# A change to a kernel

A Trainium2 kernel in raw Bass. Each change is traced through the code before it is run; then its result is given, and at the end why.

## The inputs

The reference program's inputs, by name, type and shape:

~~~text
x: float32 [2, 1024, 256]
cond_1024: float32 [2, 256]
L0_cond_ln1_w: float32 [256]
L0_cond_ln1_b: float32 [256]
L0_cond_ln2_w: float32 [256]
L0_cond_ln2_b: float32 [256]
L0_cond_wq: float32 [256, 256]
L0_cond_bq: float32 [256]
L0_cond_wk: float32 [256, 256]
L0_cond_bk: float32 [256]
L0_cond_wv: float32 [256, 256]
L0_cond_bv: float32 [256]
L0_cond_wo: float32 [256, 256]
L0_cond_bo: float32 [256]
L0_cond_wt_attn: float32 [256, 512]
L0_cond_bt_attn: float32 [512]
L0_cond_wt_ffn: float32 [256, 512]
L0_cond_bt_ffn: float32 [512]
L0_cond_w1: float32 [256, 1024]
L0_cond_b1: float32 [1024]
L0_cond_w2: float32 [1024, 256]
L0_cond_b2: float32 [256]
~~~

## The kernel

This version passes the check below. Parts that the changes do not touch are left out, as marked.

~~~python
from contextlib import ExitStack
import concourse.bass as bass
from concourse import mybir
F32 = mybir.dt.float32
F32R = mybir.dt.float32r
ACT = mybir.ActivationFunctionType
ALU = mybir.AluOpType
AX_X = mybir.AxisListType.X
P = 128
EPS = 1e-5
TERMS = [(0, 0), (0, 1), (1, 0)]
LN_W, LN_B, BT, COND, BQ, BK, B1, B2, BV = (0, 12), (2, 14), (4, 16), 8, 20, 22, 24, 32, 34
NFIRST, NCOLS = 12, 36
def layer_program(nc, x, cond, ln1_w, ln1_b, ln2_w, ln2_b, wq, bq, wk, bk, wv, bv, wo, bo,
                  wt_attn, bt_attn, wt_ffn, bt_ffn, w1, b1, w2, b2, out):
    B, S, D = x.shape
    F = w1.shape[1]
    H = 16
    HD = D // H
    DC = D // P
    FC = F // P
    NT = B * S // P
    TB = S // P
    VW = HD + 1
    KS = len(TERMS) * HD
    ROWS = 64
    TG = B * S // 512
    PAIRS = B * H // 2
    PER_BLOCK = PAIRS // (B * DC)
    SLOTS = 4
    STEPS = PAIRS * TB
    LEAD = 13
    AHEAD = 2
    PROBS = AHEAD + 1
    FULLS = 3
    SCORE_ORDER = (1, 0, 3, 2)
    M_ORDER = (0, 1, 2, 3)
    W_AT = 4
    SCALE = float(HD) ** -0.5
    assert (D, F, S, B, HD) == (256, 1024, 1024, 2, 16)
    x_tiles = x.rearrange("b (t p) d -> p (b t) d", p=P)
    out_tiles = out.rearrange("b (t p) d -> p (b t) d", p=P)
    with ExitStack() as ctx:
        def sb(name, shape, dt):
            return ctx.enter_context(nc.sbuf_tensor(name, shape, dt))
        def sem(name):
            return ctx.enter_context(nc.semaphore(name))
        x_sb = sb("x_sb", [P, NT, D], F32)
        attn0 = sb("attn0", [P, TB, D], F32)
# ... lines 50 to 66 left out
        bo_all = sb("bo_all", [P, D], F32)
        ident = sb("ident", [P, P], F32)
        t_mod = sb("t_mod", [P, 8, B], F32)
        mod_one = sb("mod_one", [P, 2, DC, B], F32)
        mod_mul = sb("mod_mul", [P, 2, DC, B], F32)
        mod_add = sb("mod_add", [P, 2, DC, B], F32)
        bn = sb("bn", [P, NT, 6], F32)
        mean_var = sb("mean_var", [P, NT, 2], F32)
        eps_col = sb("eps_col", [P, 1], F32)
        std = sb("std", [P, NT + 1], F32)
        rstd = sb("rstd", [P, NT], F32)
        minus_half = sb("minus_half", [P, TB], F32)
        neg_half = sb("neg_half", [P, 2, 2, 2 * TB], F32)
        neg_max = sb("neg_max", [P, 2, 2 * TB], F32R)
        neg_max_t = sb("neg_max_t", [2 * TB, 2, P], F32R)
        rsum = sb("rsum", [P, 2 * TB], F32)
        with ExitStack() as first_use:
            def sb1(name, shape, dt):
                return first_use.enter_context(nc.sbuf_tensor(name, shape, dt))
            w1_sb = sb1("w1_sb", [P, DC, F], F32)
            w2_sb = sb1("w2_sb", [P, FC, D], F32)
            probs = sb1("probs", [P, PROBS, 4, 512], F32)
            parts = sb1("parts", [P, 4, S], F32R)
        xn2_of_0 = sb("xn2_of_0", [P, 2, DC, S], F32R)
        xn2_of_1 = sb("xn2_of_1", [P, 2, DC, S], F32R)
# ... lines 92 to 102 left out
        psum = ctx.enter_context(nc.psum_tensor("psum", [P, 8, 512], F32))
        PV_BANK = 7
        first_rows_in, other_rows_in = sem("first_rows_in"), sem("other_rows_in")
        wt_in = [sem("wt_attn_in"), sem("wt_ffn_in")]
        x_in = [sem(f"x_in{tg}") for tg in range(TG)]
        wqk_in, wv_in, wo_in, bo_in, w12_in = sem("wqk_in"), sem("wv_in"), sem("wo_in"), sem("bo_in"), sem("w12_in")
        ident_made, ones_made, v_ones_made, zeros_made = (
            sem("ident_made"), sem("ones_made"), sem("v_ones_made"), sem("zeros_made"))
        cols_psum, cols_ready = sem("cols_psum"), sem("cols_ready")
        mod_psum, mod_step = sem("mod_psum"), sem("mod_step")
        stats_step, var_ready, std_ready, rstd_ready = (
            sem("stats_step"), sem("var_ready"), sem("std_ready"), sem("rstd_ready"))
        xhat_ready = sem("xhat_ready")
        act_psum, act_done = sem("act_psum"), sem("act_done")
        dve_psum, dve_done = sem("dve_psum"), sem("dve_done")
        hid_psum, hid_full_ready = sem("hid_psum"), sem("hid_full_ready")
        smax_psum, smax_read = sem("smax_psum"), sem("smax_read")
        full_high, full_split = sem("full_high"), sem("full_split")
        stack_in = [sem(f"stack_in{s}") for s in range(SLOTS)]
        neg_ready = sem("neg_ready")
        max_row_in = [sem(f"max_row_in{i}") for i in range(2)]
        pv_step, out_t_ready = sem("pv_step"), sem("out_t_ready")
        rsum_ready = sem("rsum_ready")
        bo_added, w_high_made, w_split = sem("bo_added"), sem("w_high_made"), sem("w_split")
        stats2_step, var2_ready, std2_ready, rstd2_ready = (
            sem("stats2_step"), sem("var2_ready"), sem("std2_ready"), sem("rstd2_ready"))
        minus_half_made = sem("minus_half_made")
        xhat2_ready = sem("xhat2_ready")
        hid_high_ready, hid_ready = sem("hid_high_ready"), sem("hid_ready")
        out_stored = sem("out_stored")
        PIECES = {"T": 1, "Q": 2, "K": 2, "V": 2, "turn": 1, "out": 1, "A": 1, "O": 2, "N": 1, "H": 1,
                  "Y": FC, "Z": 1}
        ON_VECTOR = ("turn", "out", "O", "Z")
        def pieces(*items):
            return [item + (i,) for item in items for i in range(PIECES[item[0]])]
        def block_items(k):
            return [(side, k, tgl) for tgl in range(2) for side in "QK"]
        head_work = (pieces(("T", 0, 0), ("T", 0, 1)) + pieces(*block_items(0)[:2]) +
                     pieces(("T", 1, 0), ("T", 1, 1)) + pieces(*block_items(0)[2:]) +
                     pieces(("V", 0, 0), ("V", 0, 1), ("V", 1, 0)))
        side_work = {s: [] for s in range(-LEAD, STEPS)}
        def spread(first, per_step, work):
            for i, piece in enumerate(work):
                side_work[first + i // per_step].append(piece)
        for p in range(PAIRS):
            spread(TB * (p + 1) - LEAD, 1, pieces(("turn", p, 0)))
            if p + 1 < PAIRS:
                spread(TB * (p + 1), 1, pieces(("out", p, 0)))
        spread(-LEAD, 2, pieces(("V", 1, 1), *block_items(1)))
        spread(-LEAD + 5, 2, pieces(*[("T", tg, c) for tg in (2, 3) for c in range(DC)]))
        spread(-LEAD + 7, 2, pieces(*[("V", tg, pr) for tg in (2, 3) for pr in range(2)]))
        spread(32, 1, pieces(*block_items(2)))
        spread(64, 1, pieces(*block_items(3)))
# ... lines 156 to 159 left out
        MOMENTS = (76, 77, 78, 79, 82, 83, 84, 85)
        early_hidden = [("H", 0, f) for f in range(3)]
        for f in range(3):
            spread(STEPS - LEAD + 1 + 2 * f, 1, pieces(early_hidden[f]))
        def hidden(tg, *chunks):
            return pieces(*[("H", tg, f) for f in chunks])
        def outputs(tg, *chunks):
            return [("Y", tg, c, f) for f in chunks for c in range(DC)]
        tail_work = (pieces(("out", PAIRS - 1, 0)) + hidden(0, 3) + pieces(("A", 2, 1), ("A", 3, 1)) +
                     hidden(0, 4) + pieces(("O", 2, 0), ("O", 2, 1)) + hidden(0, 5) +
                     pieces(("O", 3, 0), ("O", 3, 1)) + hidden(0, 6, 7) + outputs(0, 0, 1, 2, 3, 4, 5) +
                     pieces(*[("N", tg, c) for tg in (2, 3) for c in range(DC)]) + outputs(0, 6, 7))
        for tg in range(1, TG):
            tail_work += (hidden(tg, 0, 1) + pieces(("Z", tg - 1, 0), ("Z", tg - 1, 1)) +
                          hidden(tg, *range(2, FC)) + outputs(tg, *range(FC)))
        tail_work += pieces(("Z", TG - 1, 0), ("Z", TG - 1, 1))
        bank, before, place = {}, {}, {}
        order = {"scalar": [], "vector": [], "hidden": []}
        HELD, FILL, BACK = 1e6, 0.4, 0.15
        READ = {"M": 0.6, "E": 0.48, "turn": 0.3, "out": 0.8}
        def split_side(s):
            return s < -AHEAD and bool(side_work[s])
        def sequence(s):
            unit, step = s + LEAD, s + AHEAD
            maxima, scores = unit < STEPS, 0 <= step < STEPS
            if s < 0:
                weighing = []
            elif s % TB in (0, TB - 1):
                weighing = [(2, slice(0, 512))]
            else:
                weighing = [(2, slice(0, 256)), (4, slice(256, 512))]
            line = []
            for couple in range(4):
                line += [("PV", queries) for at, queries in weighing if at == couple]
                if couple == W_AT and not split_side(s):
                    line.append("W")
                if couple == 2 and split_side(s):
                    line.append("W0")
                if maxima:
                    line.append(("M", M_ORDER[couple]))
                if scores:
                    line.append(("E", couple))
            line += [("PV", queries) for at, queries in weighing if at == 4]
            if W_AT == 4 or split_side(s):
                line.append("W")
            return line
        def reader(item):
            return "hidden" if item[0] == "H" else "vector" if item[0] in ON_VECTOR or item[0] == "M" else "scalar"
        def plan():
            free, last = {n: 0.0 for n in range(7)}, {n: None for n in range(7)}
            clock = {"pe": 0.0, "scalar": 0.0, "vector": 0.0, "hidden": 0.0}
            def visit(piece, cost):
                item, i = piece[:-1], piece[-1]
                if i == 0:
                    n = min(free, key=lambda m: free[m])
                    clock["pe"] = max(clock["pe"], min(free[n], HELD))
                    bank[item], before[item] = n, last[n]
                    free[n], last[n] = HELD, item
                clock["pe"] += cost
                if i == PIECES.get(item[0], 1) - 1:
                    who = reader(item)
                    if item[0] != "M":
                        place[item] = len(order[who]) + 1
                        order[who].append(item)
                    start = max(clock["pe"] + FILL, clock[who])
                    clock[who] = start + (0.0 if who == "hidden" else READ.get(item[0], 0.6))
                    free[bank[item]] = start + READ.get(item[0], 0.6) + BACK
                    if item in early_hidden:
                        free[bank[item]] += 50.0
            for piece in head_work:
                visit(piece, 0.9)
            for s in range(-LEAD, STEPS):
                unit, step = s + LEAD, s + AHEAD
                for token in sequence(s):
                    if token[0] == "PV":
                        clock["pe"] += 0.1 + token[1].stop / 512.0 * 0.9 - token[1].start / 512.0 * 0.9
                    elif token == "W":
                        for piece in side_work[s][1 if split_side(s) else 0:]:
                            visit(piece, 0.9 if piece[0] in "QKVO" else 0.5)
                    elif token == "W0":
                        for piece in side_work[s][:1]:
                            visit(piece, 0.9)
                    else:
                        kind, couple = token
                        if kind == "M":
                            visit(("M", unit) + divmod(couple, 2) + (0,), 0.13)
                        else:
                            visit(("E", step, SCORE_ORDER[couple], 0), 0.13)
            free[PV_BANK], last[PV_BANK] = clock["pe"] + 1.0, ("pv", PAIRS - 1)
            for piece in tail_work:
                visit(piece, {"H": 1.4, "Y": 0.7}.get(piece[0], 0.6))
        plan()
        def finished(item):
            return {"scalar": act_done, "vector": dve_done, "hidden": hid_full_ready}[reader(item)], place[item]
        def bank_free(item):
            last = before[item]
            if last is None:
                return []
            if last[0] == "M":
                _, unit, side, h = last
                return [(smax_read, 4 * unit + M_ORDER.index(2 * side + h) + 1)]
            if last[0] == "pv":
                return [(out_t_ready, last[1] + 1)]
            return [finished(last)]
        def closed_in(work, who):
            return [piece[:-1] for piece in work
                    if piece[-1] == PIECES[piece[0]] - 1 and reader(piece) == who]
        through_full = [item for item in order["scalar"] if item[0] in "QKN"]
        full_index = {item: i for i, item in enumerate(through_full)}
        def pair_of(p):
            b, c = divmod(p // PER_BLOCK, DC)
            return b, c, 2 * (p % PER_BLOCK)
        def stack_side(p, h, n, side):
            slot = 2 * (p % SLOTS) + side
            return stack[ROWS * h:ROWS * h + n, slot, :]
        def part_tokens(item):
            if item[0] == "N":
                _, tg, c = item
                tokens = slice((tg % 2) * 512, (tg % 2) * 512 + 512)
                return [xn2_of[tg // 2][:, n, c, tokens] for n in range(2)]
            side, _, tgl = item
            return [parts[:, 2 * (side == "K") + n, tgl * 512:(tgl + 1) * 512] for n in range(2)]
        def load_x(engine, tg):
            tiles = slice(4 * tg, 4 * tg + 4)
            engine.dma_start(x_sb[:, tiles, :], x_tiles[:, tiles, :]).then_inc(x_in[tg], 16)
        def load_head(engine, p, h):
            b, c, head = pair_of(p)
            slot, p0 = 2 * (p % SLOTS), HD * (head + h)
            for t, (q_part, k_part) in enumerate(TERMS):
                row = ROWS * h + t * HD
                engine.dma_start(stack[row:row + HD, slot:slot + 2, :].bitcast(F32),
                                 parts[p0:p0 + HD, q_part:3 + k_part:2 + k_part - q_part, :].bitcast(F32)
                                 ).then_inc(stack_in[p % SLOTS], 16)
        def normalise2(engine, t):
            engine.tensor_scalar(xhat2[:, t // 4 % 2, t % 4, :], x_sb[:, t, :], mean_var[:, t, 0:1],
                                 rstd[:, t:t + 1], ALU.subtract, ALU.mult).then_inc(xhat2_ready, 1)
        LOADS = 2 * len(TERMS) * 16
        block = ctx.enter_context(nc.Block())
        @block.sync
        def _(sp):
            def load_rows(rows, at, vec, landed):
                r = vec.rearrange("(r k) -> r k", k=P)
                sp.dma_start(rows[at:at + r.shape[0], :], r).then_inc(landed, 16)
# ... lines 303 to 314 left out
            def store_max(p):
                sp.wait_ge(*finished(("turn", p, 0)))
                for h in range(2):
                    row = ROWS * h + KS
                    sp.dma_start(stack[row:row + 1, 2 * (p % SLOTS), :].bitcast(F32),
                                 neg_max_t[TB * h:TB * h + TB, p % 2, :].bitcast(F32)).then_inc(max_row_in[p % 2], 16)
# ... lines 321 to 355 left out
            def split(item):
                n = full_index[item]
                pool.wait_ge(*finished(item))
                high, low = part_tokens(item)
                nc.gpsimd.tensor_copy(high, full[:, n % FULLS, :]).then_inc(full_high, 1)
                pool.wait_ge(full_high, n + 1)
                nc.gpsimd.tensor_tensor(low, full[:, n % FULLS, :], high, ALU.subtract).then_inc(full_split, 1)
            def split_block(k):
                for p in range(PER_BLOCK * (k - 1), PER_BLOCK * k):
                    pool.wait_ge(stack_in[p % SLOTS], LOADS * (p // SLOTS + 1))
                for item in block_items(k):
                    split(item)
            def add_bo(b):
                pool.wait_ge(bo_in, 16)
                pool.wait_ge(xhat_ready, TB * (b + 1))
                for t in range(TB * b, TB * (b + 1)):
                    nc.gpsimd.tensor_tensor(x_sb[:, t, :], x_sb[:, t, :], bo_all[:, :], ALU.add).then_inc(bo_added, 1)
            def root2(b):
                tiles = slice(b * TB, (b + 1) * TB)
                pool.wait_ge(var2_ready, TB * (b + 1))
                nc.gpsimd.tensor_scalar(std[:, tiles], mean_var[:, tiles, 1], EPS, None, ALU.add).then_inc(std2_ready, 1)
                pool.wait_ge(std2_ready, b + 1)
                pool.wait_ge(minus_half_made, 1)
                nc.gpsimd.tensor_tensor(rstd[:, tiles], std[:, tiles], minus_half[:, :], ALU.pow).then_inc(rstd2_ready, 1)
            def split_weight(i, high, low, w):
                nc.gpsimd.tensor_copy(high[:, :, :], w[:, :, :]).then_inc(w_high_made, 1)
                pool.wait_ge(w_high_made, i + 1)
                nc.gpsimd.tensor_tensor(low[:, :, :], w[:, :, :], high[:, :, :], ALU.subtract).then_inc(w_split, 1)
# ... lines 384 to 403 left out
        def _(pe):
            def zero_sums(times):
                for _ in range(times):
                    nc.tensor.matmul(psum[:, PV_BANK, :], out_t[:, 0:P], out_t[:, :], start=True, stop=True)
# ... lines 408 to 415 left out
            def modulation(which):
                pe.wait_ge(wt_in[which], 16)
                for f in range(4):
                    for c in range(DC):
                        last = nc.tensor.matmul(psum[:, (5, 4)[which], f * B:(f + 1) * B],
                                                wt_sb[:, which, c, f * P:(f + 1) * P],
                                                cols[:, COND + c:COND + c + 3:2],
                                                start=(c == 0), stop=(c == DC - 1))
                last.then_inc(mod_psum, 1)
# ... lines 425 to 428 left out
            def side_piece(kind, *rest):
                item, piece = (kind,) + rest[:-1], rest[-1]
                to = psum[:, bank[item], :]
                if piece == 0:
                    for free in bank_free(item):
                        pe.wait_ge(*free)
                if kind == "T":
                    _, tg, c = item
# ... lines 437 to 441 left out
                elif kind in "QK":
                    _, k, tgl = item
                    b, c = divmod(k, DC)
                    tokens = slice(tgl * 512, (tgl + 1) * 512)
                    if piece == 0:
                        pe.wait_ge(*finished(("T", 2 * b + tgl, DC - 1)))
                        pe.wait_ge(wqk_in, 32)
                    mm = nc.tensor.matmul(to, (wq_sb if kind == "Q" else wk_sb)[:, piece, c * P:(c + 1) * P],
                                          xn_t[:, piece, tokens], start=(piece == 0), stop=(piece == DC - 1))
                    if piece == DC - 1:
                        mm.then_inc(act_psum, 1)
                elif kind == "V":
                    _, tg, pr = item
                    token = ((4 * tg + 2 * pr + piece) % TB) * P
                    if piece == 0:
                        pe.wait_ge(*finished(("T", tg, DC - 1)))
                        pe.wait_ge(wv_in, 16)
                    for k in range(DC):
                        last = nc.tensor.matmul(to[:, piece * D:(piece + 1) * D], xn_t[:, k, token:token + P],
                                                wv_sb[:, k, :], start=(k == 0), stop=(k == DC - 1))
                    if piece == 1:
                        last.then_inc(act_psum, 1)
                elif kind == "turn":
                    _, p, _ = item
                    pe.wait_ge(neg_ready, p + 1)
                    nc.tensor.transpose(to[0:2 * TB, 0:P], neg_max[:, p % 2, :].bitcast(F32),
                                        ident[:, :]).then_inc(dve_psum, 1)
                elif kind == "out":
                    _, p, _ = item
                    pe.wait_ge(out_t_ready, p + 1)
                    for t in range(4):
                        last = nc.tensor.transpose(to[:, t * P:(t + 1) * P], out_t[:, t * P:(t + 1) * P], ident[:, :])
                    last.then_inc(dve_psum, 1)
                elif kind == "A":
                    _, tg, c = item
                    b = tg // 2
                    pe.wait_ge(*finished(("out", PER_BLOCK * (DC * b + c + 1) - 1, 0)))
# ... lines 479 to 520 left out
                else:
# ... lines 522 to 528 left out
                    last.then_inc(dve_psum, 1)
            def three_products(to, w, act, first, last):
                for i, (a, b) in enumerate(((0, 0), (0, 1), (1, 0))):
                    mm = nc.tensor.matmul(to, w[a], act[b], start=first and i == 0, stop=last and i == 2)
                return mm
            def score_max(unit, side, h):
                p, qc = divmod(unit, TB)
                for free in bank_free(("M", unit, side, h)):
                    pe.wait_ge(*free)
                nc.tensor.matmul(psum[:, bank["M", unit, side, h], :],
                                 stack_side(p, h, KS, 0)[:, qc * P:(qc + 1) * P],
                                 stack_side(p, h, KS, 1)[:, side * 512:(side + 1) * 512],
                                 start=True, stop=True).then_inc(smax_psum, 1)
            def score_exp(step, j):
                p, kc = divmod(step, TB)
                half, h = divmod(j, 2)
                for free in bank_free(("E", step, j)):
                    pe.wait_ge(*free)
                queries = stack_side(p, h, KS + 1, 0).rearrange("r (t e q) -> r e t q", e=2, q=P)
                nc.tensor.matmul(psum[:, bank["E", step, j], :],
                                 stack_side(p, h, KS + 1, 1)[:, kc * P:(kc + 1) * P],
                                 queries[:, half, :, :],
                                 start=True, stop=True).then_inc(act_psum, 1)
            def weigh_values(step, queries):
                p, kc = divmod(step, TB)
                b, c, head = pair_of(p)
                pe.wait_ge(act_done, place["E", step, SCORE_ORDER[-1]])
                if kc == 0:
                    if p % (PAIRS // B) == 0:
                        pe.wait_ge(*finished(("V", 2 * b + 1, 1)))
                        pe.wait_ge(v_ones_made, 1)
                    if p:
                        pe.wait_ge(out_t_ready, p)
                for j in range(4):
                    last = nc.tensor.matmul(psum[32 * j:32 * j + VW, PV_BANK, queries],
                                            v_sb[:, b, kc, c * (H // DC) + head + j % 2, :], probs[:, step % PROBS, j, queries],
                                            start=(kc == 0), stop=(kc == TB - 1))
                if queries.stop == 512:
                    last.then_inc(pv_step, 1)
# ... lines 568 to 572 left out
            for s in range(-LEAD, STEPS):
                unit, step = s + LEAD, s + AHEAD
                maxima, scores = unit < STEPS, 0 <= step < STEPS
                if maxima and unit % TB == 0:
                    p = unit // TB
                    pe.wait_ge(stack_in[p % SLOTS], LOADS * (p // SLOTS + 1))
                if scores and step % TB == 0:
                    p = step // TB
                    pe.wait_ge(max_row_in[p % 2], 32 * (p // 2 + 1))
                for token in sequence(s):
                    if token[0] == "PV":
                        weigh_values(s, token[1])
                    elif token == "W":
                        for piece in side_work[s][1 if split_side(s) else 0:]:
                            side_piece(*piece)
                    elif token == "W0":
                        for piece in side_work[s][:1]:
                            side_piece(*piece)
                    else:
                        kind, couple = token
                        if kind == "M":
                            score_max(unit, *divmod(couple, 2))
                        else:
                            score_exp(step, SCORE_ORDER[couple])
            for piece in tail_work:
                side_piece(*piece)
        @block.scalar
        def _(act):
            load_x(act, 0)
            act.dma_start(first_rows[COND:COND + DC * B, :],
                          cond.rearrange("b (c k) -> (b c) k", k=P)).then_inc(first_rows_in, 16)
            act.dma_start(wt_sb[:, 0, :, :], wt_attn.rearrange("(c k) n -> k c n", k=P)).then_inc(wt_in[0], 16)
            def deviation(tg):
                act.wait_ge(var_ready, tg + 1)
                nc.scalar.activation(std[:, 4 * tg:4 * tg + 4], mean_var[:, 4 * tg:4 * tg + 4, 1],
                                     ACT.Sqrt, bias=eps_col[:, 0:1]).then_inc(std_ready, 1)
            def read_bank(item):
                kind, which, part = item
                src = psum[:, bank[item], :]
                act.wait_ge(act_psum, place[item])
                if kind == "T":
                    b, tokens = which // 2, slice((which % 2) * 512, (which % 2) * 512 + 512)
                    nc.scalar.activation(xn_t[:, part, tokens], src, ACT.Identity, bias=mod_add[:, 0, part, b:b + 1],
                                         scale=mod_mul[:, 0, part, b:b + 1]).then_inc(act_done, 1)
                elif kind in "QK":
                    n, col = full_index[item], (BQ if kind == "Q" else BK) + which % DC
                    if n >= FULLS:
                        act.wait_ge(full_split, n - FULLS + 1)
                    nc.scalar.activation(full[:, n % FULLS, :], src, ACT.Identity,
                                         bias=cols[:, col:col + 1]).then_inc(act_done, 1)
                elif kind == "V":
                    b, kc = which // 2, (4 * which + 2 * part) % TB
                    nc.scalar.copy(v_sb[:, b, kc:kc + 2, :, 0:HD],
                                   src.rearrange("p (t h d) -> p t h d", t=2, h=H)).then_inc(act_done, 1)
                elif kind == "A":
                    nc.scalar.activation(attn_t[:, which % 2, part, :], src, ACT.Identity,
                                         bias=cols[:, BV + part:BV + part + 1]).then_inc(act_done, 1)
                elif kind == "N":
                    n, b = full_index[item], which // 2
                    act.wait_ge(full_split, n - FULLS + 1)
                    nc.scalar.activation(full[:, n % FULLS, :], src, ACT.Identity, bias=mod_add[:, 1, part, b:b + 1],
                                         scale=mod_mul[:, 1, part, b:b + 1]).then_inc(act_done, 1)
                elif kind == "Y":
                    if which and part == 0:
                        act.wait_ge(dve_psum, place["Z", which - 1, 1])
                    nc.scalar.activation(mlp_out_t[:, part, :], src, ACT.Identity,
                                         bias=cols[:, B2 + part:B2 + part + 1]).then_inc(act_done, 1)
            def exponentials(step, j):
                act.wait_ge(act_psum, place["E", step, j])
                nc.scalar.activation(probs[:, step % PROBS, j, :], psum[:, bank["E", step, j], :], ACT.Exp,
                                     scale=SCALE).then_inc(act_done, 1)
            def gelu(tg, f):
                n = tg * FC + f
                act.wait_ge(hid_psum, n + 1)
                if n >= 4:
                    act.wait_ge(hid_ready, n - 3)
                nc.scalar.activation(hid_full[:, n % 4, :], psum[:, bank["H", tg, f], :], ACT.Gelu,
                                     bias=cols[:, B1 + f:B1 + f + 1]).then_inc(hid_full_ready, 1)
            deviation(0)
# ... lines 652 to 657 left out
                    deviation(2)
                    deviation(3)
                    nc.scalar.activation(std[:, NT:NT + 1], eps_col[:, 0:1], ACT.Exp)
                    act.wait_ge(ones_made, 2)
                    act.wait_ge(full_split, 4)
                    load_head(act, 0, 1)
                read_bank(item)
            for s in range(-LEAD, STEPS):
                step = s + AHEAD
                if 0 <= step < STEPS:
                    if step >= PROBS:
                        act.wait_ge(pv_step, step - PROBS + 1)
                    for j in SCORE_ORDER[:2]:
                        exponentials(step, j)
                if s >= 0 and s % TB == TB - 1:
                    p = s // TB
                    act.wait_ge(pv_step, s + 1)
                    if p:
                        act.wait_ge(dve_psum, place["out", p - 1, 0])
                    nc.scalar.copy(out_t[:, :], psum[:, PV_BANK, :]).then_inc(out_t_ready, 1)
                if 0 <= step < STEPS:
                    for j in SCORE_ORDER[2:]:
                        exponentials(step, j)
                for item in closed_in(side_work[s], "scalar"):
                    read_bank(item)
            for f in range(2):
                gelu(0, f)
            for item in (("A", 2, 1), ("A", 3, 1)):
                read_bank(item)
            for f in range(2, FC):
                gelu(0, f)
            for tg in (2, 3):
                for c in range(DC):
                    read_bank(("N", tg, c))
# ... lines 692 to 699 left out
        def _(dve):
            nc.vector.memset(eps_col[:, :], EPS).then_inc(stats_step, 1)
            nc.vector.memset(out_t[:, :], 0.0).then_inc(zeros_made, 1)
            def stats(tg):
                dve.wait_ge(x_in[tg], 16)
                for t in range(4 * tg, 4 * tg + 4):
                    nc.vector.bn_stats(bn[:, t, :], x_sb[:, t, :]).then_inc(stats_step, 1)
                dve.wait_ge(stats_step, 1 + 4 * (tg + 1))
                for t in range(4 * tg, 4 * tg + 4):
                    last = nc.vector.bn_aggr(mean_var[:, t, :], bn[:, t, :])
                last.then_inc(var_ready, 1)
            def normalise(tg):
                dve.wait_ge(std_ready, tg + 1)
                tiles = slice(4 * tg, 4 * tg + 4)
                nc.vector.reciprocal(rstd[:, tiles], std[:, tiles]).then_inc(rstd_ready, 1)
                dve.wait_ge(rstd_ready, tg + 1)
                if tg >= 2:
                    dve.wait_ge(act_psum, place["T", tg - 2, DC - 1])
                for t in range(4 * tg, 4 * tg + 4):
                    nc.vector.tensor_scalar(xhat[:, t % TB, :], x_sb[:, t, :], mean_var[:, t, 0:1],
                                            rstd[:, t:t + 1], ALU.subtract, ALU.mult).then_inc(xhat_ready, 1)
            t_mod_v = t_mod[:, :, :].rearrange("p (l s c) b -> p l s c b", l=2, s=2)
            def modulation(l):
                done = 5 * l
                dve.wait_ge(mod_psum, l + 1)
                dve.wait_ge(cols_ready, l + 1)
                nc.vector.tensor_tensor(t_mod[:, 4 * l:4 * l + 4, :],
                                        psum[:, (5, 4)[l], 0:4 * B].rearrange("p (f b) -> p f b", b=B),
                                        cols[:, BT[l]:BT[l] + 4].unsqueeze(2).broadcast_to([P, 4, B]),
                                        ALU.add).then_inc(mod_step, 1)
                dve.wait_ge(mod_step, done + 1)
                nc.vector.tensor_scalar(mod_one[:, l, :, :], t_mod_v[:, l, 1, :, :], 1.0, None,
                                        ALU.add).then_inc(mod_step, 1)
                dve.wait_ge(mod_step, done + 2)
                for dst, at in ((mod_mul, LN_W[l]), (mod_add, LN_B[l])):
                    nc.vector.tensor_tensor(dst[:, l, :, :], mod_one[:, l, :, :],
                                            cols[:, at:at + DC].unsqueeze(2).broadcast_to([P, DC, B]),
                                            ALU.mult).then_inc(mod_step, 1)
                dve.wait_ge(mod_step, done + 4)
                nc.vector.tensor_tensor(mod_add[:, l, :, :], mod_add[:, l, :, :], t_mod_v[:, l, 0, :, :],
                                        ALU.add).then_inc(mod_step, 1)
            def columns(first, last, at, n):
                dve.wait_ge(cols_psum, n)
                nc.vector.tensor_copy(cols[:, first:last], psum[:, at, 0:last - first]).then_inc(cols_ready, 1)
            def split(item):
                n = full_index[item]
                dve.wait_ge(*finished(item))
                high, low = part_tokens(item)
                nc.vector.tensor_copy(high, full[:, n % FULLS, :]).then_inc(full_high, 1)
                dve.wait_ge(full_high, n + 1)
                nc.vector.tensor_tensor(low, full[:, n % FULLS, :], high, ALU.subtract).then_inc(full_split, 1)
            columns(0, NFIRST, 4, 1)
# ... lines 752 to 754 left out
            modulation(0)
            normalise(1)
            columns(NFIRST, NCOLS, 6, 2)
            stats(2)
            for item in block_items(0)[:2]:
                split(item)
            stats(3)
            for item in block_items(0)[2:]:
                split(item)
            modulation(1)
            normalise(2)
            normalise(3)
            def tile_max(unit, side, h):
                p, qc = divmod(unit, TB)
                tile = 4 * unit + M_ORDER.index(2 * side + h)
                dve.wait_ge(smax_psum, tile + 1)
                nc.vector.tensor_reduce(neg_half[:, p % 2, side, TB * h + qc:TB * h + qc + 1],
                                        psum[:, bank["M", unit, side, h], :], axis=AX_X, op=ALU.max,
                                        negate=True).then_inc(smax_read, 1)
            def both_halves(p):
                dve.wait_ge(smax_read, 4 * TB * (p + 1))
                nc.vector.tensor_tensor(neg_max[:, p % 2, :], neg_half[:, p % 2, 0, :], neg_half[:, p % 2, 1, :],
                                        ALU.min).then_inc(neg_ready, 1)
            def read_bank(item):
                kind, which, part = item
                src = psum[:, bank[item], :]
                dve.wait_ge(dve_psum, place[item])
                if kind == "turn":
                    if which >= 2:
                        dve.wait_ge(max_row_in[which % 2], 32 * (which // 2))
                    nc.vector.tensor_copy(neg_max_t[:, which % 2, :], src[0:2 * TB, 0:P]).then_inc(dve_done, 1)
                elif kind == "out":
                    b, c, head = pair_of(which)
                    sums = src.rearrange("p (t h w) -> p t h w", t=TB, h=2)
                    rs = rsum[:, :].rearrange("p (t h) -> p t h", t=TB)
                    nc.vector.reciprocal(rs, sums[:, :, :, HD]).then_inc(rsum_ready, 1)
                    dve.wait_ge(rsum_ready, which + 1)
                    feats = slice(c * P + head * HD, c * P + (head + 2) * HD)
                    nc.vector.tensor_tensor(attn_of[b][:, :, feats].rearrange("p t (h d) -> p t h d", h=2),
                                            sums[:, :, :, 0:HD], rs.unsqueeze(3).broadcast_to([P, TB, 2, HD]),
                                            ALU.mult).then_inc(dve_done, 1)
                elif kind == "O":
                    t = 4 * which + 2 * part
                    dve.wait_ge(bo_added, t + 2)
                    nc.vector.tensor_tensor(x_sb[:, t:t + 2, :], src.rearrange("p (t d) -> p t d", d=D),
                                            x_sb[:, t:t + 2, :], ALU.add).then_inc(dve_done, 1)
                else:
                    t = 4 * which + 2 * part
                    nc.vector.tensor_tensor(x_sb[:, t:t + 2, :], src.rearrange("p (t d) -> p t d", d=D),
                                            x_sb[:, t:t + 2, :], ALU.add).then_inc(dve_done, 1)
            def moments2(t):
                dve.wait_ge(*finished(("O", t // 4, t % 4 // 2)))
                nc.vector.bn_stats(bn[:, t, :], x_sb[:, t, :]).then_inc(stats2_step, 1)
            def variance2(t):
                dve.wait_ge(stats2_step, t + 1)
                nc.vector.bn_aggr(mean_var[:, t, :], bn[:, t, :]).then_inc(var2_ready, 1)
            def stats2(tg):
                for t in range(4 * tg, 4 * tg + 4):
                    moments2(t)
                for t in range(4 * tg, 4 * tg + 4):
                    variance2(t)
            for s in range(-LEAD, STEPS):
                unit = s + LEAD
                if unit < STEPS:
                    for couple in M_ORDER:
                        tile_max(unit, *divmod(couple, 2))
                    if unit % TB == TB - 1:
                        both_halves(unit // TB)
                for item in closed_in(side_work[s], "vector"):
                    read_bank(item)
                if s in MOMENTS:
                    moments2(MOMENTS.index(s))
                if s - 1 in MOMENTS:
                    variance2(MOMENTS.index(s - 1))
            def split_hidden(tg, f):
                n = tg * FC + f
                dve.wait_ge(hid_full_ready, n + 1)
                nc.vector.tensor_copy(hid_high[:, f, :], hid_full[:, n % 4, :]).then_inc(hid_high_ready, 1)
                dve.wait_ge(hid_high_ready, n + 1)
                nc.vector.tensor_tensor(hid_low[:, f, :], hid_full[:, n % 4, :], hid_high[:, f, :],
                                        ALU.subtract).then_inc(hid_ready, 1)
# ... lines 836 to 845 left out
            for f in range(4, FC):
                split_hidden(0, f)
            dve.wait_ge(rstd2_ready, 2)
            for t in range(TB, NT):
                normalise2(nc.vector, t)
# ... lines 851 to 858 left out
_INS = ["x", "cond_1024"] + ["L0_cond_" + n for n in (
    "ln1_w", "ln1_b", "ln2_w", "ln2_b", "wq", "bq", "wk", "bk", "wv", "bv", "wo", "bo",
    "wt_attn", "bt_attn", "wt_ffn", "bt_ffn", "w1", "b1", "w2", "b2")]
def kernel(**inputs):
# ... lines 863 to 867 left out
    for name in _INS:
        a = np.ascontiguousarray(inputs[name])
        arrays["in_" + name] = a
        args.append(nc.dram_tensor("in_" + name, a.shape, mybir.dt.from_np(a.dtype), kind="ExternalInput").ap())
    args.append(nc.dram_tensor("out_dram", arrays["in_x"].shape, F32, kind="ExternalOutput").ap())
# ... lines 873 to 876 left out
~~~

## The check

Each version is built for the chip and then run in the instruction-level simulator with its race detector on. The run must end, and the outputs must be finite and agree with the reference within bounds. A version can fail by a data race, a semaphore race, a deadlock, NaN or inf, wrong values, a read of memory that it has not written, or a refusal by the build. The simulator fills memory that was never written with NaN and refuses most reads of bytes that still belong to an earlier tile.

## Change 1, to the kernel above

~~~diff
--- before.py
+++ after.py
@@ -5,7 +5,7 @@
 F32R = mybir.dt.float32r
 ACT = mybir.ActivationFunctionType
 ALU = mybir.AluOpType
-AX_X = mybir.AxisListType.X
+AX_XY = mybir.AxisListType.XY
 P = 128
 EPS = 1e-5
 TERMS = [(0, 0), (0, 1), (1, 0)]
@@ -33,8 +33,8 @@
     AHEAD = 2
     PROBS = AHEAD + 1
     FULLS = 3
-    SCORE_ORDER = (1, 0, 3, 2)
-    M_ORDER = (0, 1, 2, 3)
+    SCORE_ORDER, LAST_ORDER = (1, 3, 0, 2), (1, 0, 3, 2)
+    M_ORDER, FIRST_ORDER = (0, 2, 1, 3), (0, 1, 2, 3)
     W_AT = 4
     SCALE = float(HD) ** -0.5
     assert (D, F, S, B, HD) == (256, 1024, 1024, 2, 16)
@@ -76,7 +76,6 @@
         std = sb("std", [P, NT + 1], F32)
         rstd = sb("rstd", [P, NT], F32)
         minus_half = sb("minus_half", [P, TB], F32)
-        neg_half = sb("neg_half", [P, 2, 2, 2 * TB], F32)
         neg_max = sb("neg_max", [P, 2, 2 * TB], F32R)
         neg_max_t = sb("neg_max_t", [2 * TB, 2, P], F32R)
         rsum = sb("rsum", [P, 2 * TB], F32)
@@ -119,7 +118,6 @@
         smax_psum, smax_read = sem("smax_psum"), sem("smax_read")
         full_high, full_split = sem("full_high"), sem("full_split")
         stack_in = [sem(f"stack_in{s}") for s in range(SLOTS)]
-        neg_ready = sem("neg_ready")
         max_row_in = [sem(f"max_row_in{i}") for i in range(2)]
         pv_step, out_t_ready = sem("pv_step"), sem("out_t_ready")
         rsum_ready = sem("rsum_ready")
@@ -176,7 +174,11 @@
         bank, before, place = {}, {}, {}
         order = {"scalar": [], "vector": [], "hidden": []}
         HELD, FILL, BACK = 1e6, 0.4, 0.15
-        READ = {"M": 0.6, "E": 0.48, "turn": 0.3, "out": 0.8}
+        READ = {"M": 1.15, "E": 0.48, "turn": 0.3, "out": 0.8}
+        def score_order(step):
+            return SCORE_ORDER if step - AHEAD + LEAD < STEPS else LAST_ORDER
+        def max_order(unit):
+            return M_ORDER if unit - LEAD + AHEAD >= 0 else FIRST_ORDER
         def split_side(s):
             return s < -AHEAD and bool(side_work[s])
         def sequence(s):
@@ -196,7 +198,7 @@
                 if couple == 2 and split_side(s):
                     line.append("W0")
                 if maxima:
-                    line.append(("M", M_ORDER[couple]))
+                    line.append(("M", max_order(unit)[couple]))
                 if scores:
                     line.append(("E", couple))
             line += [("PV", queries) for at, queries in weighing if at == 4]
@@ -207,12 +209,20 @@
             return "hidden" if item[0] == "H" else "vector" if item[0] in ON_VECTOR or item[0] == "M" else "scalar"
         def plan():
             free, last = {n: 0.0 for n in range(7)}, {n: None for n in range(7)}
+            couple_at = {}
             clock = {"pe": 0.0, "scalar": 0.0, "vector": 0.0, "hidden": 0.0}
             def visit(piece, cost):
                 item, i = piece[:-1], piece[-1]
                 if i == 0:
-                    n = min(free, key=lambda m: free[m])
-                    clock["pe"] = max(clock["pe"], min(free[n], HELD))
+                    if item[0] == "M":
+                        unit, side, h = item[1:]
+                        if side == 0:
+                            couple_at[h] = min(range(6), key=lambda m: max(free[m], free[m + 1]))
+                            free[couple_at[h] + 1] = HELD
+                        n = couple_at[h] + side
+                    else:
+                        n = min(free, key=lambda m: free[m])
+                    clock["pe"] = max(clock["pe"], free[n] if free[n] < HELD else 0.0)
                     bank[item], before[item] = n, last[n]
                     free[n], last[n] = HELD, item
                 clock["pe"] += cost
@@ -221,9 +231,13 @@
                     if item[0] != "M":
                         place[item] = len(order[who]) + 1
                         order[who].append(item)
+                    if item[0] == "M" and item[2] == 0:
+                        return
                     start = max(clock["pe"] + FILL, clock[who])
                     clock[who] = start + (0.0 if who == "hidden" else READ.get(item[0], 0.6))
                     free[bank[item]] = start + READ.get(item[0], 0.6) + BACK
+                    if item[0] == "M":
+                        free[bank["M", item[1], 0, item[3]]] = free[bank[item]]
                     if item in early_hidden:
                         free[bank[item]] += 50.0
             for piece in head_work:
@@ -244,7 +258,7 @@
                         if kind == "M":
                             visit(("M", unit) + divmod(couple, 2) + (0,), 0.13)
                         else:
-                            visit(("E", step, SCORE_ORDER[couple], 0), 0.13)
+                            visit(("E", step, score_order(step)[couple], 0), 0.13)
             free[PV_BANK], last[PV_BANK] = clock["pe"] + 1.0, ("pv", PAIRS - 1)
             for piece in tail_work:
                 visit(piece, {"H": 1.4, "Y": 0.7}.get(piece[0], 0.6))
@@ -256,8 +270,8 @@
             if last is None:
                 return []
             if last[0] == "M":
-                _, unit, side, h = last
-                return [(smax_read, 4 * unit + M_ORDER.index(2 * side + h) + 1)]
+                _, unit, _, h = last
+                return [(smax_read, 2 * unit + h + 1)]
             if last[0] == "pv":
                 return [(out_t_ready, last[1] + 1)]
             return [finished(last)]
@@ -463,7 +477,7 @@
                         last.then_inc(act_psum, 1)
                 elif kind == "turn":
                     _, p, _ = item
-                    pe.wait_ge(neg_ready, p + 1)
+                    pe.wait_ge(smax_read, 2 * TB * (p + 1))
                     nc.tensor.transpose(to[0:2 * TB, 0:P], neg_max[:, p % 2, :].bitcast(F32),
                                         ident[:, :]).then_inc(dve_psum, 1)
                 elif kind == "out":
@@ -552,7 +566,7 @@
             def weigh_values(step, queries):
                 p, kc = divmod(step, TB)
                 b, c, head = pair_of(p)
-                pe.wait_ge(act_done, place["E", step, SCORE_ORDER[-1]])
+                pe.wait_ge(act_done, place["E", step, score_order(step)[-1]])
                 if kc == 0:
                     if p % (PAIRS // B) == 0:
                         pe.wait_ge(*finished(("V", 2 * b + 1, 1)))
@@ -593,7 +607,7 @@
                         if kind == "M":
                             score_max(unit, *divmod(couple, 2))
                         else:
-                            score_exp(step, SCORE_ORDER[couple])
+                            score_exp(step, score_order(step)[couple])
             for piece in tail_work:
                 side_piece(*piece)
         @block.scalar
@@ -764,17 +778,13 @@
             modulation(1)
             normalise(2)
             normalise(3)
-            def tile_max(unit, side, h):
+            def head_max(unit, h):
                 p, qc = divmod(unit, TB)
-                tile = 4 * unit + M_ORDER.index(2 * side + h)
-                dve.wait_ge(smax_psum, tile + 1)
-                nc.vector.tensor_reduce(neg_half[:, p % 2, side, TB * h + qc:TB * h + qc + 1],
-                                        psum[:, bank["M", unit, side, h], :], axis=AX_X, op=ALU.max,
+                first = bank["M", unit, 0, h]
+                dve.wait_ge(smax_psum, 4 * unit + max_order(unit).index(2 + h) + 1)
+                nc.vector.tensor_reduce(neg_max[:, p % 2, TB * h + qc:TB * h + qc + 1],
+                                        psum[:, first:first + 2, :], axis=AX_XY, op=ALU.max,
                                         negate=True).then_inc(smax_read, 1)
-            def both_halves(p):
-                dve.wait_ge(smax_read, 4 * TB * (p + 1))
-                nc.vector.tensor_tensor(neg_max[:, p % 2, :], neg_half[:, p % 2, 0, :], neg_half[:, p % 2, 1, :],
-                                        ALU.min).then_inc(neg_ready, 1)
             def read_bank(item):
                 kind, which, part = item
                 src = psum[:, bank[item], :]
@@ -816,10 +826,8 @@
             for s in range(-LEAD, STEPS):
                 unit = s + LEAD
                 if unit < STEPS:
-                    for couple in M_ORDER:
-                        tile_max(unit, *divmod(couple, 2))
-                    if unit % TB == TB - 1:
-                        both_halves(unit // TB)
+                    for h in range(2):
+                        head_max(unit, h)
                 for item in closed_in(side_work[s], "vector"):
                     read_bank(item)
                 if s in MOMENTS:
~~~

### Trace

1. The diff, in order.
 - `AX_X` becomes `AX_XY`.
 - `SCORE_ORDER` becomes `(1, 3, 0, 2)` with `LAST_ORDER` `(1, 0, 3, 2)`. `M_ORDER` becomes `(0, 2, 1, 3)` with `FIRST_ORDER` `(0, 1, 2, 3)`.
 - `neg_half` (SBUF) and `neg_ready` (semaphore) go.
 - `READ["M"]` is 1.15, and `score_order(step)` and `max_order(unit)` are added.
 - `sequence` uses `max_order`. `plan` gives the two sides of a head adjacent banks through `couple_at`, and visits E in `score_order`.
 - `bank_free` waits `smax_read >= 2 * unit + h + 1`. `turn` waits `2 * TB * (p + 1)`.
 - `weigh_values` and the PE loop use `score_order(step)`.
 - `tile_max` and `both_halves` become `head_max`, which writes `neg_max` directly. The vector loop calls it twice per unit.

2. The `head_max` wait. `divmod(couple, 2)` gives (side, h). Under `M_ORDER` the PE issues (0,0), (1,0), (0,1), (1,1). `index(2 + h) + 1` is 2 for h=0 and 4 for h=1, so unit 20 waits `smax_psum` 82 and 84. Under `FIRST_ORDER` the values are 3 and 4, so unit 0 waits 3 and 4. Each wait covers both sides of its head. The matmuls complete in program order according to the Trainium skill's TensorE page, so the counts are sound.

3. Can a pair lose its second bank before side 1 is visited? Side 0 sets `free[couple_at[h] + 1] = HELD`, and other items take the minimum of `free`. In the first steps (s < -2) both pairs are open at once, which holds four of the seven banks, and a "W0" piece may take a fifth. Two banks remain for any other item. In steady state one pair is open, plus at most one Q, K or O spread over two steps. With pair (1,2) and bank 4 held, (5,6) is still available. `last` of the second bank is untouched until side 1, so `before` for that bank is right.

4. Release of M banks. `smax_read` rises once per head: unit 0 gives 1 and 2, unit 127 gives 255 and 256. `bank_free` asks for `2 * unit + h + 1` on either bank of the pair, which matches. A PE wait on head 0 inside the same unit, for M(0,1), is met because `head_max(unit, 0)` needs only the first two matmuls. No cycle arises there.

5. `neg_max` reuse. Pair 0's turn waits `smax_read >= 16`, the sum over units 0 to 7. It sits at s=-5 (unit 8), before later maxima. Unit 16 rewrites half 0 of `neg_max`. Before that, the vector queue has passed `dve.wait_ge(dve_psum, place[item])` for turn 0 in step s=-5, so the transpose has finished its read. Columns `TB * h + qc` cover 0 to 15, so every column is written before the transpose.

6. Operands of the reduction. The input is `psum[:, first:first + 2, :]`, [128, 2, 512] fp32, with `first` at most 5, so it stays in banks 0 to 6 and never reaches bank 7. The advanced details page of the Trainium skill allows one instruction to read several PSUM banks. The output is one 4-byte column in SBUF, and maximum is not an accumulating sum. Rounding to F32R is monotone, so taking it after the maximum changes nothing. The removed semaphore has no remaining printed user.

7. The exponentials. The PE and `plan` use `score_order(step)`, which returns `LAST_ORDER` when `step - 2 + 13 >= 128`, that is for steps 117 to 127. Does the scalar queue follow? Its printed lines are outside every hunk: `for j in SCORE_ORDER[:2]: exponentials(step, j)` and `for j in SCORE_ORDER[2:]: exponentials(step, j)`. The scalar queue therefore runs 1, 3, 0, 2 in every step. For steps up to 116 both sides agree.

8. A late step, 123, with `place` of j=1 called a. Then `place` of j=0 is a+1, of j=3 is a+2, of j=2 is a+3. On the scalar queue:
 - j=1 waits `act_psum >= a`, and its end makes `act_done` = a.
 - j=3 waits a+2, and its end makes `act_done` = a+1.
 - j=0 waits a+1, and its end makes a+2.
 - j=2 makes a+3.
 The value a+1, which `finished(("E", 123, 0))` takes to mean "j=0 was read", is reached by the read of j=3.

9. Does an item depend on that value? `early_hidden` items are placed at s=116, 118 and 120, and their banks get `+= 50.0`. From s=121 on, four banks serve four E items per step, with no maxima because unit >= 128. Choosing the smallest `free` makes them cycle, so E(124, 0) falls on the bank of E(123, 0). `score_exp(124, 0)` waits `act_done >= a+1` and then writes that bank. At that count the scalar engine has finished j=1 and j=3 of step 123 and is only starting `exponentials(123, 0)`, which reads the same bank.

10. Does another wait close it? E(124, 0) is issued at couple 1 of s=122. The "PV" token of that step comes at couple 2 or 4 and waits for step 122's values only. The previous step's "PV" covers step 121. E(124, 1) waits only for count a. `probs` reuse orders the scalar queue behind the PE, not the reverse. Nothing orders the PE write after the scalar read. The PSUM page of the Trainium skill also says a TensorE write and a ScalarE read in one bank and quadrant collide.

11. Could the mismatch hang first? j=3 of step 124 needs E(124, 3), whose bank waits for the third count of step 123. The scalar queue finishes all four of step 123 before step 124, so this proceeds. `weigh_values` waits for j=2, last in both orders, so its count a+3 is true. Finite values could be damaged as a consequence, but the unordered access is met first.

12. Weighing. The paired maxima, their bank releases and `neg_max` close. The tail order does not: from step 117 on, `act_done` is counted in an order that the scalar queue does not follow, and with four banks left the PE is normally waiting on exactly that count. The forecast is a data race in PSUM between the score matmul and the exponential read, reported by the race detector near the end of attention.

Verdict before the run: it fails with a data race (chance of passing: 4 in 100).

### Result

The version failed with a data race.

~~~text
PsumBankConflict: PSUM bank conflict (core 0): PE WRITE(psum) and the earlier Activation READ(psum) both use PSUM bank 5, partitions 0-31, and nothing orders them: the earlier instruction is Activation instruction #538 and engine PE is only synchronized with Activation instructions through #537.
Prior Instruction I-5908 : ACT Activation wait:S[act_psum]>=512 out=[dt.float32@probs_set:[[6144, 128], [1, 512]]] in=[dt.float32@psum_set+2560:[[4096, 128], [1, 512]], 0, 0.25, 0] func=ActivationFunctionType.Exp  update:S[act_done]++1
Current Instruction I-3889 :  PE Matmult wait:S[act_done]>=512 out=[dt.float32@psum_set+2560:[[4096, 128], [1, 512]]] in=[dt.float32r@stack_set+4224:[[8192, 49], [256, 4], [1, 128]], dt.float32r@stack_set+5888:[[8192, 49], [1, 128]]] start_tensor_calc=True stop_tensor_calc=True tile_size=(64, 128) tile_position=(0, 0)  update:S[act_psum]++1
~~~

## Trying a fix

Steps 7 to 10 found it. Here `act_done` 512, the place of E(117, 0), comes from j=3, Activation #537. The read behind `act_psum>=512`, #538 on bank 5, is unordered with the PE's j=2 write. The scalar queue must follow `score_order(step)`, which keeps the planned tail order.

~~~diff
--- before.py
+++ after.py
@@ -682,5 +682,5 @@
                     if step >= PROBS:
                         act.wait_ge(pv_step, step - PROBS + 1)
-                    for j in SCORE_ORDER[:2]:
+                    for j in score_order(step)[:2]:
                         exponentials(step, j)
                 if s >= 0 and s % TB == TB - 1:
@@ -691,5 +691,5 @@
                     nc.scalar.copy(out_t[:, :], psum[:, PV_BANK, :]).then_inc(out_t_ready, 1)
                 if 0 <= step < STEPS:
-                    for j in SCORE_ORDER[2:]:
+                    for j in score_order(step)[2:]:
                         exponentials(step, j)
                 for item in closed_in(side_work[s], "scalar"):
~~~

Planner, PE and scalar queue now use one order, so count 512 means that j=0 of step 117 was read. Up to step 116 nothing changes. No count or allocation moves, and j=2 stays last for `weigh_values`. The `out_t` copy still stands between the second and third exponentials, after scores the PE issues before its values. The remaining risk is a second fault in the tail's bank choices, which the first run never reached. Chance of passing: 91 in 100.

The patched version passed the check.

The run confirms that one order for the planner, the PE and the scalar queue clears the reported conflict, and that the tail passes the check; the patched version was not run on a chip. The patch cures the fault and gives up no part of the change. No run tested a hunk alone, but by the code either alone would read one j twice and leave another out from step 117 on.

## Why change 1 failed

The rule that decides comes from the code: `place` is a position in a count, and `act_done` rises by one for each read whatever its item, so a target names the right read only where the scalar queue follows the planned order. In the passing kernel one constant `SCORE_ORDER` served both queues.

A chip could be harmed too: by the skill's PSUM page, a TensorE write and a ScalarE read of one bank and quadrant collide when they overlap in time, with error 1004 and mostly wrong read data (not run).

The trace in hindsight. The forecast was right. Steps 7 and 8 hold and decided it: the switch of order at step 117, and `act_done` = a+1 reached by the read of j=3.

Step 9 chose a later example, "E(124, 0) falls on the bank of E(123, 0)". It rests on the planner's bank cycling and on side work partly left out, and no run reached it in the failing order. The reported matmul is issued at s=116, five steps before that bank analysis begins at s=121. Step 10's argument carries over: the first "PV" of s=116 waits only for step 116.

The patched version passes, which settles for the check the questions of steps 3 to 6 on paired banks, `smax_read` and `neg_max`.

To carry over. When a change alters an issue order, for instance by making it depend on the step, and semaphore targets are computed from that order, check every queue that increments the semaphore, including loops outside the diff that still use the old constant, at the first step where the two orders differ.
